# A change to a kernel

A Trainium2 kernel in Tile. Each change is traced through the code before it is run; then its result is given, and at the end why.

## The inputs

From the reference program:

~~~python
kernel_name = 'mk_adj_resnorm_d4_adj_256_0c1270'
~~~

The reference program's inputs, by name, type and shape:

~~~text
x: float32 [128, 128, 256]
adj: float32 [128, 128]
L0_gnn_W_lin: float32 [256, 256]
L0_gnn_W_val: float32 [256, 256]
L0_gnn_a: float32 [4, 64]
L0_gnn_W_out: float32 [256, 256]
L0_gnn_src: int32 [512]
L0_gnn_dst: int32 [512]
L1_gnn_W1: float32 [256, 512]
L1_gnn_W2: float32 [512, 1024]
L1_gnn_W3: float32 [1024, 256]
L2_gnn_W: float32 [3, 256, 256]
L2_gnn_bias: float32 [256]
L3_gnn_W1: float32 [512, 256]
L3_gnn_b1: float32 [512]
L3_gnn_g1: float32 [512]
L3_gnn_be1: float32 [512]
L3_gnn_W2: float32 [256, 512]
L3_gnn_b2: float32 [256]
L3_gnn_g2: float32 [256]
L3_gnn_be2: float32 [256]
~~~

## The kernel

This version passes the check below. Parts that the changes do not touch are left out, as marked.

~~~python
from contextlib import ExitStack
import concourse.bass as bass
import concourse.tile as tile
from concourse import mybir
from concourse.masks import make_identity
from concourse._compat import with_exitstack
F32 = mybir.dt.float32
I32 = mybir.dt.int32
BF16 = mybir.dt.bfloat16
AF = mybir.ActivationFunctionType
ALU = mybir.AluOpType
AX = mybir.AxisListType
PSUM = bass.MemoryType.PSUM
DRAM = bass.MemoryType.DRAM
SLOPE = 0.2
LOG_EPS = 1e-8
# ... lines 17 to 22 stand in the diff
    nc = tc.nc
    B, N, D = x.shape
    H, DH = a.shape
    E = src.shape[0]
    P = 128
    assert N == P and D == 2 * P and E == 4 * P and H * DH == D and DH == 64
    NE = E // P
    DC = D // P
    QB = 4
    NQ = B // QB
    R = QB * H
    F1, F2 = w1.shape[1], w2.shape[1]
    K1, K2 = F1 // P, F2 // P
# ... lines 36 to 40 left out
    def ctile(shape, name, dtype=F32, pool=const):
        return pool.tile(shape, dtype, tag=name, name=name)
    def ps(name):
        return psum.tile([P, 512], F32, tag="ps", name=name)
# ... lines 45 to 47 left out
    att_dram = [ctile([N * N + E, R], f"attd{q}", pool=dram) for q in range(2)]
    ident = ctile([P, P], "ident")
    make_identity(nc, ident)
    eps = ctile([P, 1], "eps")
    nc.vector.memset(eps, EPS)
    ones = ctile([P, P], "ones")
    nc.vector.memset(ones, 1.0)
# ... lines 55 to 62 left out
    def batch_norm(stats, c, vecs, scale, shift, slot):
# ... lines 64 to 67 left out
        nc.vector.tensor_scalar(t[:, 3:4], t[:, 0:1], b, b, op0=ALU.add, op1=ALU.subtract)
        nc.vector.reciprocal(t[:, 2:3], t[:, 2:3])
# ... lines 70 to 85 left out
    def norm_apply(pool, r, mv, sd):
        n = r.shape[1]
        rs = pool.tile([P, n], F32, tag="ln_rs", name="ln_rs", bufs=3)
        nc.vector.reciprocal(rs, sd)
# ... lines 90 to 95 left out
    with ExitStack() as phase:
        cst = phase.enter_context(tc.tile_pool(name="cst", bufs=1))
        class Quad:
            pe = None
        class Seven:
            def __init__(self, mm, part, out):
                self.mm, self.part, self.out = mm, part, out
            def p1(self):
                self.y = ps("y")
                self.mm(self.y, "A11", "B11", True)
                self.k1 = self.part(self.y, 0)
            def p5(self):
                self.z = ps("z")
                self.mm(self.z, "S1", "T1", True)
            def p2(self):
                x = ps("x")
                self.mm(x, "A12", "B21", True)
                self.out(0, 0, x, self.k1)
            def p6(self):
                self.mm(self.y, "S2", "T2", False)
                self.k2 = self.part(self.y, 1)
            def p7(self):
                self.mm(self.y, "S3", "T3", False)
                self.k3 = self.part(self.y, 2)
                self.out(1, 1, self.z, self.k3)
            def p4(self):
                self.mm(self.y, "A22", "T4", False)
                self.out(1, 0, self.y, None)
            def p3(self):
                self.mm(self.z, "S4", "B22", False)
                self.out(0, 1, self.z, self.k2)
# ... lines 127 to 137 left out
        quads = [Quad() for _ in range(NQ)]
        def cload(shape, name, ap, eng=None, dtype=F32, pool=cst):
# ... lines 140 to 142 left out
        ws = phase.enter_context(tc.tile_pool(name="ws", bufs=2))
        wk = phase.enter_context(tc.tile_pool(name="wk", bufs=2))
        def load_x(q, tag="xr", bufs=3, pool=wk):
            t = pool.tile([P, QB, D], F32, tag=tag, name=f"{tag}{q}", bufs=bufs)
            nc.sync.dma_start(t, x[q * QB:(q + 1) * QB].rearrange("b n d -> n b d"))
            return t
        quads[0].xr = load_x(0)
        wqv = cload([P, DC, 2 * D], "wqv", w_qv_t.rearrange("(c p) f -> p c f", p=P))
        a_sb = cload([P, N], "adj", adj)
        a_bc = ctile([P, D], "a_bc", pool=cst)
        wt_t = ctile([P, N], "wt_t", pool=cst)
        split_t = ctile([P, 2, N], "split_t", pool=cst)
        diag_bc = ctile([P, N], "diag_bc", pool=cst)
        ahat_t = ctile([P, N], "ahat_t", pool=cst)
        src_idx = ctile([P, NE], "src_idx", I32, cst)
        dst_idx = ctile([P, NE], "dst_idx", I32, cst)
        att_idx = ctile([P, NE], "att_idx", I32, cst)
        log_col = ctile([P, NE], "log_col", pool=cst)
        keep_f = ctile([R, E], "keep_f", BF16, cst)
# ... lines 162 to 167 stand in the diff
            copy = copy or nc.vector.tensor_copy
            s = quads[k]
            s.xts = []
            for j in range(0, QB, 2):
                pt = ps("pt").rearrange("p (b c n) -> p b c n", b=2, c=DC)
                for t in range(2):
                    for c in range(DC):
                        nc.tensor.transpose(pt[:, t, c, :], xg[:, j + t, c * P:(c + 1) * P], ident)
                xt = temp("xt").rearrange("p (b c n) -> p b c n", b=2, c=DC)
                copy(xt, pt)
                s.xts.append(xt)
        def values(k, i, copy=None, qt=None, xv=None):
            copy = copy or nc.vector.tensor_copy
            s = quads[k]
            if i == 0:
                s.qt = wk.tile([P, QB, D], F32, tag="xb", name=f"qt{k}", bufs=1) if qt is None else qt
                s.xv = ws.tile([P, QB, D], F32, tag="xv", name=f"xv{k}", bufs=3) if xv is None else xv
            pq = ps("pq")
            for c in range(DC):
                nc.tensor.matmul(pq, s.xts[i // 2][:, i % 2, c, :], wqv[:, c, :], start=(c == 0), stop=(c == DC - 1))
            nc.scalar.copy(s.qt[:, i, :], pq[:, :D])
            copy(s.xv[:, i, :], pq[:, D:])
            if i == QB - 1 and k > 0:
                spill(k)
# ... lines 192 to 195 left out
        def weight_blocks(w, t):
            b = {f"B{c + 1}{h + 1}": w[:, c, h * 256:(h + 1) * 256] for c in range(2) for h in range(2)}
            b.update(T1=b["B12"], T2=t[:, 0], T3=t[:, 1], T4=t[:, 2])
            sums_b(b, b)
            return b
# ... lines 201 to 215 left out
        def queries(k, room):
            s = quads[k]
            s.qt = wk.tile([P, QB, D], F32, tag="xb", name=f"qt{k}", bufs=1)
            s.xv = ws.tile([P, QB, D], F32, tag="xv", name=f"xv{k}", bufs=3)
            a = node_blocks(s.xts, room)
            def part(bank, i):
                nc.scalar.copy(room[2 + i], bank)
                return room[2 + i]
            def out(row, col, bank, kept_):
                to = (s.qt, s.xv)[col][:, 2 * row:2 * row + 2, :].rearrange("p b d -> p (b d)")
                if kept_ is None:
                    nc.scalar.copy(to, bank)
                else:
                    nc.vector.tensor_add(to, bank, kept_)
            return Seven(node_product(a, queries.blocks), part, out)
        def gather(k):
            quads[k].z = {c: z_buffer(k, c) for c in range(NE - 1)}
            for t in range(2):
                for c in range(NE - 1):
                    gather_one(k, t, c)
        def z_buffer(k, c):
            return ws.tile([P, QB * D], F32, tag="zs", name=f"zs{k}_{c}", bufs=NE - 1)
        def gather_one(k, t, c):
            s = quads[k]
            idx, op = ((src_idx, ALU.bypass), (dst_idx, ALU.add))[t]
# ... lines 241 to 249 stand in the diff
            for c in range(NE):
                pz = ps("pz")
                nc.tensor.matmul(pz, onehot[:, c * P:(c + 1) * P], s.qt[:, 2 * h:2 * h + 2, :], start=True, stop=True)
                nc.scalar.copy(s.z[c][:, h * 512:(h + 1) * 512], pz)
        def sorted_scores(k, perm, chunks=range(NE)):
            s = quads[k]
            if 0 in chunks:
                s.pe = ps("pe")
            for c in chunks:
                nc.tensor.matmul(s.pe[:R, :], s.es[:, c, :], perm[:, c, :], start=(c == 0), stop=(c == NE - 1))
# ... lines 260 to 266 stand in the diff
            nc.vector.tensor_mul(z3, z3, a_bc.unsqueeze(1).to_broadcast([P, QB, D]))
            nc.vector.reduce_sum(s.es[:, c, :], z.rearrange("p (r d) -> p r d", d=DH), axis=AX.X)
            if weight is not None:
                nc.vector.tensor_scalar(s.es[:, c, :], s.es[:, c, :], weight[:, c:c + 1], None, op0=ALU.add)
            elif c == NE - 1:
# ... lines 272 to 313 stand in the diff
            return wk.tile([P, R * N], F32, tag="adc", name="adc", bufs=1)
        def by_row(k, j, copy=None):
            s = quads[k]
            if j == 0:
                s.adc = adc_tile().rearrange("p (r s) -> p r s", r=R)
            (copy or nc.scalar.copy)(s.adc[:, j * H:(j + 1) * H, :],
                                     s.ad.rearrange("p (s r) -> p r s", r=R)[:, j * H:(j + 1) * H, :])
        def aggregate(k):
            s = quads[k]
            s.yts = yts = []
            for j in range(0, QB, 2):
                py = ps("py").rearrange("p (b c n) -> p b c n", b=2, c=DC)
                for t in range(2):
                    for dc in range(DC):
                        for h in range(2):
                            r0 = (j + t) * H + dc * 2 + h
                            d0 = dc * P + h * DH
                            nc.tensor.matmul(py[h * DH:(h + 1) * DH, t, dc, :], s.xv[:, j + t, d0:d0 + DH], s.adc[:, r0, :],
                                             start=True, stop=True, tile_position=(0, h * DH))
                yt = temp("yt").rearrange("p (b c n) -> p b c n", b=2, c=DC)
                nc.scalar.copy(yt, py)
                yts.append(yt)
        def stage_a(k):
            s = quads[k]
            yts = s.yts
            for j in range(0, QB, 2):
                po = ps("po").rearrange("p (b d) -> p b d", d=D)
                for t in range(2):
                    for dc in range(DC):
                        nc.tensor.matmul(po[:, t, :], yts[j // 2][:, t, dc, :], wo[:, dc, :],
                                         start=(dc == 0), stop=(dc == DC - 1))
                xj = s.xr[:, j:j + 2, :]
                nc.vector.tensor_add(xj, xj, po)
                layer_norm(wk, xj)
        def mix1(k, j):
            s = quads[k]
            pm = ps("pm").rearrange("p (b c n) -> p b c n", b=2, c=DC)
            for t in range(2):
                for dc in range(DC):
                    nc.tensor.matmul(pm[:, t, dc, :], s.xr[:, j + t, dc * P:(dc + 1) * P], wt_t,
                                     start=True, stop=True)
            mx = temp("mx").rearrange("p (b c n) -> p b c n", b=2, c=DC)
            nc.scalar.copy(mx, pm)
            if j == 0:
                s.mx = {}
                s.h1 = {}
                s.m2 = m2_tile().rearrange("p (t c b n) -> p t c b n", t=7, c=2, b=2)
            s.mx[j] = mx
        def first(k, i):
            s = quads[k]
            ph = ps("ph")
            for dc in range(DC):
                nc.tensor.matmul(ph, s.mx[i // 2 * 2][:, i % 2, dc, :], w1_sb[:, dc, :],
# ... lines 367 to 371 left out
        def first_seven(k):
            s = quads[k]
            room = room_of("adc", 4)
            a = node_blocks([s.mx[0], s.mx[2]], room)
            def part(bank, i):
                to = room[2 + i % 2]
                nc.scalar.copy(to, bank)
                return to
            def out(row, col, bank, kept_):
                h1 = temp("h1")
                if kept_ is not None:
                    nc.vector.tensor_add(h1, bank, kept_)
                nc.scalar.activation(h1, bank if kept_ is None else h1, AF.Relu)
                for t in range(2):
                    for c in range(2):
                        s.h1[2 * row + t, 2 * col + c] = h1[:, (2 * t + c) * P:(2 * t + c + 1) * P]
            return Seven(node_product(a, first_seven.blocks), part, out)
        B11, B21, B22, T1, T2, T3, T4 = range(7)
        def m2_tile():
            return wk.tile([P, 7 * 2 * 2 * N], F32, tag="m2", name="m2", bufs=1)
        def mix2(k, i):
            s = quads[k]
            pm = ps("pm2").rearrange("p (r c n) -> p r c n", r=2, n=N)
            for c in range(K1):
                nc.tensor.matmul(pm[:, c // 2, c % 2, :], s.h1[i, c], wt_t, start=True, stop=True)
            m2 = [s.m2[:, t, :, i % 2, :] for t in range(7)]
            if i < 2:
                nc.vector.tensor_copy(s.m2[:, B11:B21 + 1, :, i, :], pm)
                return
            nc.scalar.copy(m2[B22], pm[:, 1])
            nc.vector.tensor_sub(m2[T1], pm[:, 0], m2[B11])
            nc.vector.tensor_sub(m2[T3], m2[B22], pm[:, 0])
# ... lines 404 to 407 left out
        def second_sums():
            blocks = {"A11": w2_sb[:, :2, :512], "A12": w2_sb[:, 2:, :512], "A21": w2_sb[:, :2, 512:],
                      "A22": w2_sb[:, 2:, 512:], "S1": w2_s[:, 0], "S2": w2_s[:, 1], "S4": w2_s[:, 2]}
            blocks["S3"] = blocks["A21"]
            sums_a(blocks, blocks)
            second.blocks = blocks
        def second(k, between):
            s = quads[k]
            s.h2 = [wk.tile([P, 2, QB, N], F32, tag="h2", name=f"h2_{g}", bufs=4) for g in range(4)]
            y, z, x = [None] * 2, [None] * 2, [None] * 2
            p1, u2, u3 = [None] * 2, [None] * 2, [None] * 2
            def product(bank, g, blk_a, blk_b):
                new = bank[g] is None
                if new:
                    bank[g] = ps("ph2").rearrange("p (i b n) -> p i b n", i=2, b=2)
                wa = second.blocks[blk_a]
# ... lines 424 to 430 left out
            def keep(to, g, name):
                to[g] = temp(name).rearrange("p (i b n) -> p i b n", i=2, b=2)
                nc.scalar.copy(to[g], y[g])
# ... lines 434 to 437 left out
            def relu(g, row, col, src_=None):
                h = block(g, row, col)
                nc.scalar.activation(h, h if src_ is None else src_, AF.Relu)
            def after(i):
                for f in between.get(i, ()):
                    f()
            product(y, 0, "A11", B11)
            keep(p1, 0, "p1")
            after(0)
            product(y, 1, "A11", B11)
            keep(p1, 1, "p1")
            after(1)
            product(x, 0, "A12", B21)
            total(0, 0, 0, x, p1)
# ... lines 452 to 462 left out
            total(1, 0, 0, x, p1)
# ... lines 464 to 491 left out
        def third(k, j):
            s = quads[k]
            p3 = ps("p3")
            for t in range(2):
                for f in range(K2):
                    if f == K2 // 2:
                        yield
                    nc.tensor.matmul(p3[:, t * D:(t + 1) * D], s.h2[f // 2][:, f % 2, j + t, :], w3_sb[:, f, :],
                                     start=(f == 0), stop=(f == K2 - 1))
                if t == 0:
                    yield
            s3 = temp("s3")
            nc.scalar.copy(s3, p3)
            if j == 0:
                s.s3 = {}
            s.s3[j] = s3
        def third_mix(k, j):
            s = quads[k]
            po = ps("po1")
            nc.tensor.matmul(po, wt_t, s.s3[j], start=True, stop=True)
            xj = s.xr[:, j:j + 2, :]
            nc.vector.tensor_add(xj, xj, po.rearrange("p (b d) -> p b d", d=D))
            s.mv = norm_stats(wk, xj)
        def third_norm(k, j):
            s = quads[k]
            xj = s.xr[:, j:j + 2, :]
            norm_apply(wk, xj, s.mv, norm_root(wk, s.mv))
            if j == 0:
                s.xb = wk.tile([P, QB, D], F32, tag="xb", name=f"xb{k}", bufs=1)
            nc.gpsimd.tensor_add(s.xb[:, j:j + 2, :], xj, bias.unsqueeze(1).to_broadcast([P, 2, D]))
        def stage_e(k):
            s = quads[k]
            mss, po, pt = {}, None, None
            def mix(i):
                nonlocal pt
                ms = wk.tile([P, 3 * DC * N], F32, tag="ms", name="ms").rearrange("p (k c n) -> p k c n", k=3, c=DC)
                pm = ps("pm3").rearrange("p (c k n) -> p c k n", c=DC, k=2)
# ... lines 529 to 531 left out
                nc.scalar.copy(ms[:, 1:3].rearrange("p k c n -> p c k n"), pm)
                pt = ps("pt3")[:, :DC * N].rearrange("p (c n) -> p c n", c=DC)
                for dc in range(DC):
                    nc.tensor.transpose(pt[:, dc, :], s.xr[:, i, dc * P:(dc + 1) * P], ident)
                nc.vector.tensor_mul(ms[:, 0], pt, diag_bc.unsqueeze(1).to_broadcast([P, DC, N]))
                mss[i] = ms
            def prod(i):
                nonlocal po
                if i % 2 == 0:
                    po = ps("po2").rearrange("p (b d) -> p b d", d=D)
# ... lines 542 to 549 left out
            yield
            prod(0)
            yield
            mix(2)
            prod(1)
            yield
            mix(3)
            layer_norm(wk, s.xr[:, 0:2, :])
            prod(2)
            yield
            prod(3)
            layer_norm(wk, s.xr[:, 2:4, :])
            nc.sync.dma_start(x3_dram[k], s.xr.rearrange("p b d -> p (b d)"))
        def stage_f(k):
            s = quads[k]
            wide = [wk.tile([P, 3 * DC * N], F32, tag="ms", name="ag") for _ in range(DC)]
            ag = [w[:, :QB * N] for w in wide]
            s.spare = [w[:, QB * N:] for w in wide]
            pas = [ps("pa") for _ in range(DC)]
# ... lines 569 to 572 left out
            for dc, pa in enumerate(pas):
                nc.scalar.copy(ag[dc], pa)
            s.ag = ag
        def hidden_sums():
            blocks = {f"A{o + 1}{h + 1}": l3w1[:, h, o * 256:(o + 1) * 256] for o in range(2) for h in range(2)}
            for i in range(4):
                blocks[f"S{i + 1}"] = l3w1_s[:, i]
            sums_a(blocks, blocks)
            hidden.blocks = blocks
# ... lines 582 to 584 left out
        def hidden(k, room):
# ... lines 586 to 591 left out
            def mm(bank, i, j, new):
                for f in range(2):
                    nc.tensor.matmul(bank[:, f * half:(f + 1) * half], hidden.blocks[i][:, f * P:(f + 1) * P], b[j],
                                     start=new and f == 0, stop=f == 1, skip_group_check=True)
            def part(bank, i):
                nc.scalar.copy(room[1 + i], bank)
                return room[1 + i]
            def out(row, col, bank, kept_):
                to = zt[:, 2 * row:2 * row + 2, col * half:(col + 1) * half]
                bank = bank.rearrange("p (f n) -> p f n", f=2)
                if kept_ is None:
                    nc.scalar.copy(to, bank)
# ... lines 604 to 611 left out
        def hidden_last(k, c):
# ... lines 613 to 615 left out
            ph = ps("ph3")
# ... lines 617 to 622 left out
        cst2 = phase.enter_context(tc.tile_pool(name="cst2", bufs=1))
        wo = ctile([P, DC, D], "wo", pool=cst2)
        w1_sb = ctile([P, DC, F1], "w1", pool=cst2)
        w1_s = ctile([P, 3, F1 // 2], "w1_s", pool=cst2)
# ... lines 627 to 635 left out
        def scratch(name, dtype=F32):
            if not halves_left:
                t = wk.tile([P, 2, E], F32, tag="h2", name=name, bufs=4)
                halves_left.extend((t[:, 1], t[:, 0]))
            t = halves_left.pop()
            return t if dtype == F32 else t.bitcast(dtype)
        def run(*parts):
            for p in parts:
                p()
        def iteration(k):
            a, c, b, e, g = k - 1, k, k + 1, k + 2, k + 3
            has_c, has_b, has_e, has_g = c < NQ, b < NQ, e < NQ, g < NQ
            if has_b and b > 2:
                quads[b].xr = load_x(b)
            if has_c:
                late_sums(c)
            parts = quads[a].layer2 if a > 0 else iter(())
            for _ in range(3):
                next(parts, None)
            if has_e:
                score(e, 0)
# ... lines 657 to 664 stand in the diff
                if has_b:
                    for j, i in enumerate((1, 3, 8, 10)):
                        between[i].append(lambda j=j: by_row(b, j))
                if has_g:
                    between[11].append(lambda: values_in(g, quads[g].xg))
                second(c, between)
            if has_g and g + 1 < NQ:
# ... lines 672 to 677 stand in the diff
            if not has_c:
# ... lines 679 to 691 stand in the diff
                q.p7()
            run(h.p2, h.p6)
            next(steps, None)
# ... lines 695 to 701 stand in the diff
            run(h.p4, h.p3)
            hidden_stats(a)
            if has_g:
# ... lines 705 to 711 stand in the diff
                attention(e)
                scatter(e)
            rest = third(c, 2)
            if not has_b:
                next(rest)
                third_mix(c, 0)
                third_norm(c, 0)
                for _ in rest:
                    pass
                third_mix(c, 2)
                third_norm(c, 2)
                quads[c].layer2 = stage_e(c)
                next(quads[c].layer2)
                return
            mix1(b, 0)
            mix1(b, 2)
            third_mix(c, 0)
            next(rest)
            w = first_seven(b)
            third_norm(c, 0)
            next(rest)
            run(w.p1, w.p5, w.p2)
            next(rest)
            w.p6()
            next(rest, None)
            w.p7()
            third_mix(c, 2)
            w.p4()
            w.p3()
            third_norm(c, 2)
            quads[c].layer2 = stage_e(c)
            next(quads[c].layer2)
            for i in range(QB):
                mix2(b, i)
# ... lines 746 to 800 stand in the diff
            for t, ap in ((0, src), (1, dst)):
                nc.scalar.dma_start(cols_i[:, t, :], ap.rearrange("(c p) -> p c", p=P))
            for t, ap in ((0, src), (1, dst)):
                nc.scalar.dma_start(rows_i[t], bass.AP(tensor=ap.tensor, offset=ap.offset, ap=[[0, P], [1, E]]))
            nc.scalar.dma_start(a_bc, bass.AP(tensor=a.tensor, offset=a.offset, ap=[[0, P], [1, D]]))
            pos = scratch("pos")
            nc.gpsimd.iota(pos, pattern=[[1, E]], base=0, channel_multiplier=0,
                           allow_small_or_imprecise_dtypes=True)
            small = [wk.tile([P, NE], F32, tag=f"small{i}", name=f"small{i}", bufs=1) for i in range(8)]
            pos_col, key_col, rank, pair_col, count, again, picked, weight = small
            nc.gpsimd.iota(pos_col, pattern=[[P, NE]], base=0, channel_multiplier=1,
                           allow_small_or_imprecise_dtypes=True)
            borrowed = m2_tile()
            zero = borrowed[:, :N * R]
            nc.gpsimd.memset(zero, 0.0)
            nc.vector.memset(keep_f, 0.0)
            nc.vector.memset(keep_b, 0.0)
            ends = wk.tile([P, 4, NE], F32, tag="ends", name="ends", bufs=1)
            nc.vector.tensor_copy(ends[:, :2, :], cols_i)
            nc.vector.scalar_tensor_tensor(key_col, ends[:, 0, :], float(E), pos_col, op0=ALU.mult, op1=ALU.add)
            adj_idx = wk.tile([P, NE], I32, tag="adj_idx", name="adj_idx", bufs=1)
            nc.vector.scalar_tensor_tensor(adj_idx, ends[:, 0, :], float(N), ends[:, 1, :], op0=ALU.mult, op1=ALU.add)
            onehot = scratch("onehot")
            nc.vector.tensor_scalar(onehot, rows_i[0], pos_col[:, 0:1], None, op0=ALU.is_equal)
            nc.vector.scalar_tensor_tensor(onehot, rows_i[1], pos_col[:, 0:1], onehot, op0=ALU.is_equal, op1=ALU.add)
            key_row = scratch("key_row")
            nc.vector.scalar_tensor_tensor(key_row, rows_i[0], float(E), pos, op0=ALU.mult, op1=ALU.add)
            less = scratch("less")
            for c in range(NE):
                nc.vector.tensor_scalar(less, key_row, key_col[:, c:c + 1], 0.0, op0=ALU.is_lt, op1=ALU.add,
# ... lines 831 to 834 left out
            src_wide = wk.tile([P, NE, R], F32, tag="src_wide", name="src_wide", bufs=1)
            nc.vector.tensor_copy(src_wide, ends[:, 0, :].unsqueeze(2).to_broadcast([P, NE, R]))
# ... lines 837 to 840 left out
            quads[1].xr = load_x(1)
            nc.sync.dma_start(wo, w_out_t.rearrange("(c p) f -> p c f", p=P))
            nc.sync.dma_start(att_dram[0][:N * N, :].rearrange("(t s) r -> t (s r)", s=N), zero)
            quads[2].xr = load_x(2)
            nc.sync.dma_start(w1_sb, w1.rearrange("(c p) f -> p c f", p=P))
            nc.sync.dma_start(att_dram[1][:N * N, :].rearrange("(t s) r -> t (s r)", s=N), zero)
            quads[3].xg = load_x(3, "xg", 1, ws)
# ... lines 848 to 857 left out
            quads[0].z = {c: z_buffer(0, c) for c in range(NE - 1)}
            quads[0].z[NE - 1] = z2[:, 0, :]
            values_in(0, quads[0].xr, nc.scalar.copy)
            for h in range(2):
                for i in range(2):
                    values(0, 2 * h + i, nc.scalar.copy,
                           xv=borrowed[:, N * R:N * R + QB * D].rearrange("p (b d) -> p b d", d=D))
                ends_sum(0, h, onehot)
            pair_row = scratch("pair_row")
            nc.vector.scalar_tensor_tensor(pair_row, rows_i[1], float(N), rows_i[0], op0=ALU.mult, op1=ALU.add)
            nc.vector.scalar_tensor_tensor(pair_col, ends[:, 1, :], float(N), ends[:, 0, :], op0=ALU.mult, op1=ALU.add)
            same = scratch("same")
            for c in range(NE):
                nc.vector.tensor_scalar(same, pair_row, pair_col[:, c:c + 1], 0.0, op0=ALU.is_equal, op1=ALU.add,
# ... lines 872 to 875 left out
            nc.vector.scalar_tensor_tensor(weight, picked, LOG_EPS, count, op0=ALU.add, op1=ALU.mult)
            nc.scalar.activation(weight, weight, AF.Ln)
            nc.vector.scalar_tensor_tensor(ends[:, 3, :], again, DROP, weight, op0=ALU.mult, op1=ALU.add)
            nc.vector.scalar_tensor_tensor(weight, pos_col, float(N * N), pair_col, op0=ALU.add, op1=ALU.subtract)
            nc.vector.tensor_mul(weight, weight, again)
            nc.vector.tensor_add(ends[:, 2, :], weight, pair_col)
            pc = ps("pcol")[:, :NE * 4].rearrange("p (c t) -> p c t", t=4)
# ... lines 883 to 887 left out
            pr = ps("src_row")
            for c in range(NE):
                nc.tensor.matmul(pr[:R, :], src_wide[:, c, :], perm[:, c, :], start=(c == 0), stop=(c == NE - 1))
            src_row = scratch("src_row")
            nc.scalar.copy(src_row[:R, :], pr[:R, :])
            values_in(1, quads[1].xr, nc.scalar.copy)
            for c in range(2):
                score(0, c, ends[:, 3, :])
                values(1, 2 * c, nc.scalar.copy)
                values(1, 2 * c + 1, nc.scalar.copy)
            nc.vector.tensor_tensor(keep_f[:, 1:], src_row[:R, 1:], src_row[:R, :E - 1], op=ALU.is_equal)
            nc.vector.tensor_tensor(keep_b[:, :E - 1], src_row[:R, 1:], src_row[:R, :E - 1], op=ALU.is_equal)
            for rs, kp in ((reset_f, keep_f), (reset_b, keep_b)):
                nc.vector.tensor_scalar(rs, kp, 1.0, BIG, op0=ALU.subtract, op1=ALU.mult)
            for c in range(2, NE):
                score(0, c, ends[:, 3, :])
            sorted_scores(0, perm, range(NE - 1))
            sorted_columns((0, 1))
# ... lines 906 to 982 stand in the diff
            for k in range(1, NQ + 1):
                iteration(k)
    with ExitStack() as phase:
        bufs = phase.enter_context(tc.tile_pool(name="bufs", bufs=1))
        cst = phase.enter_context(tc.tile_pool(name="cst3", bufs=1))
        keep = phase.enter_context(tc.tile_pool(name="keep", bufs=1))
        wk = phase.enter_context(tc.tile_pool(name="wk3", bufs=2))
        st2 = ctile([P, DC, NQ, 6], "st2", pool=cst)
        NZ, NT = 8, 4
        def buf(name, tag="zbuf"):
            return bufs.tile([P, 2 * QB * N], F32, tag=tag, name=name, bufs=NZ if tag == "zbuf" else NT)
        def load_z(q):
            if q == NQ - 1:
                return [kept["z"][:, 2 * h:2 * h + 2, :] for h in range(2)]
            z = [buf(f"zl{q}_{h}").rearrange("p (c n) -> p c n", c=2) for h in range(2)]
# ... lines 998 to 1002 left out
        diag2 = ctile([P, DC, P], "diag2", pool=cst)
        shift_bc = ctile([P, D], "shift_bc", pool=cst)
        wide = ctile([P, DC, P], "wide", pool=cst)
# ... lines 1006 to 1008 left out
        def spread(o):
            nc.vector.tensor_scalar(wide[:, o, :], ident, sh2[:, o:o + 1], None, op0=ALU.mult)
            nc.vector.tensor_scalar(diag2[:, o, :], ident, sc2[:, o:o + 1], None, op0=ALU.mult)
        with tc.manual_schedule(engines=None):
            ws_ = ctile([P, 4, 2, P], "l3w2_s", pool=cst)
# ... lines 1014 to 1021 left out
            def plain(q, z, jobs, last=False):
                ag = out_tile(q)
                po = [ps("po3") for _ in range(DC)]
# ... lines 1025 to 1034 left out
            class Pair:
                pass
# ... lines 1037 to 1062 left out
            def kept_copy(d, name):
                t = bufs.tile([P, QB * N], F32, tag="part", name=name, bufs=3)
                nc.scalar.copy(t, d.y)
                return t
            def result(d, o, t, bank=None, part=None):
                ag = outs[d.q + t][:, o, :]
                if bank is None:
                    nc.scalar.copy(ag, d.y)
# ... lines 1071 to 1077 left out
            def pair(d, old, new):
                if d:
                    d.y, d.x, d.zb = ps("y3"), ps("x3p"), ps("z3")
# ... lines 1081 to 1083 left out
                    d.p1 = kept_copy(d, "p1_3")
# ... lines 1085 to 1096 left out
                if d:
# ... lines 1098 to 1103 left out
                    result(d, 0, 0, d.x, d.p1)
# ... lines 1105 to 1118 left out
            for q in range(0, NQ - 2, 2):
                if q + 2 < NQ - 2:
                    pairs.append(begin(q + 2))
# ... lines 1122 to 1124 left out
                pair(pairs[d], pairs[d - 1] if d else None, pairs[d + 1] if d + 1 < n else None)
            for c in range(K3):
                relu(z_last, c)
            pair(None, pairs[-1], None)
            plain(NQ - 2, z_last, [(o, c) for o in range(DC) for c in range(K3)], True)
            x3s, sums, mvs, coefs = {}, {}, {}, {}
# ... lines 1131 to 1134 left out
            def scaled(q):
                ag = outs[q]
                pt = [ps("pt3").rearrange("p (b d) -> p b d", d=D) for _ in range(2)]
                for o in range(DC):
                    if q > 0:
                        halves(q, o, ag)
                    for j in range(2):
                        nc.tensor.transpose(pt[0][:, j, o * P:(o + 1) * P], ag[:, o, j * N:(j + 1) * N], ident)
                if q == 0:
                    pr = ps("shift_ps")[:, :D]
                    nc.tensor.matmul(pr, ones, wide.rearrange("p o n -> p (o n)"), start=True, stop=True)
                    nc.scalar.copy(shift_bc, pr)
# ... lines 1147 to 1151 left out
                nc.tensor.matmul(pt[1], ident, x3s[q][:, 2:, :], start=False, stop=True, skip_group_check=True)
# ... lines 1153 to 1203 left out
def kernel(**inputs):
# ... lines 1205 to 1234 left out
    for name, a in given.items():
        a = _np.ascontiguousarray(a)
        arrays[f"in_{name}_dram"] = a
        args.append(nc.dram_tensor(f"in_{name}_dram", a.shape, _mybir.dt.from_np(a.dtype), kind="ExternalInput").ap())
# ... lines 1239 to 1243 left out
~~~

## The check

Each version is built for the chip and then run in the instruction-level simulator with its race detector on. The run must end, and the outputs must be finite and agree with the reference within bounds. A version can fail by a data race, a semaphore race, a deadlock, NaN or inf, wrong values, a read of memory that it has not written, or a refusal by the build. The simulator fills memory that was never written with NaN and refuses most reads of bytes that still belong to an earlier tile. Tile gives a tile its slot at its first write; tiles of one tag take their slots in the order in which the code first writes them, while other ready work may be reordered; a deadlock over slots is found when the kernel is built.

## Change 1, to the kernel above

~~~diff
--- before.py
+++ after.py
@@ -17,6 +17,7 @@
 EPS = 1e-5
 BIG = 1e38
 DROP = -1e30
+GAP = 32
 @with_exitstack
 def gnn_stack(ctx: ExitStack, tc: tile.TileContext, x, adj, w_qv_t, a, w_out_t, src, dst,
               w1, w2, w3, l2_w, l2_bias, l3_w1_t, l3_b1, l3_g1, l3_be1, l3_w2_t, l3_b2, l3_g2, l3_be2, out):
@@ -162,6 +163,10 @@
         keep_b = ctile([R, E], "keep_b", BF16, cst)
         reset_f = ctile([R, E], "reset_f", BF16, cst)
         reset_b = ctile([R, E], "reset_b", BF16, cst)
+        scores = ctile([P, NE, GAP], "scores", pool=cst)
+        pair = ctile([GAP + R, E], "pair", pool=cst)
+        nc.vector.memset(scores, 0.0)
+        nc.vector.memset(pair, 0.0)
         def temp(name):
             return wk.tile([P, 512], F32, tag="t", name=name, bufs=6)
         def values_in(k, xg, copy=None):
@@ -241,9 +246,10 @@
             nc.gpsimd.indirect_dma_start(out=s.z[c], out_offset=None, in_=s.qd,
                                          in_offset=bass.IndirectOffsetOnAxis(ap=idx[:, c:c + 1], axis=0),
                                          compute_op=op)
-        def gather_last(k):
-            quads[k].z[NE - 1] = z_buffer(k, NE - 1)
-            for t in range(2):
+        def gather_last(k, steps=range(2)):
+            if 0 in steps:
+                quads[k].z[NE - 1] = z_buffer(k, NE - 1)
+            for t in steps:
                 gather_one(k, t, NE - 1)
         def ends_sum(k, h, onehot):
             s = quads[k]
@@ -260,7 +266,7 @@
         def score(k, c, weight=None):
             s = quads[k]
             if c == 0:
-                s.es = ws.tile([P, NE, R], F32, tag="es", name=f"es{k}", bufs=1)
+                s.es = scores[:, :, :R]
             z = s.z[c]
             nc.vector.scalar_tensor_tensor(z, z, SLOPE, z, op0=ALU.mult, op1=ALU.max)
             z3 = z.rearrange("p (b d) -> p b d", d=D)
@@ -272,42 +278,45 @@
                 nc.vector.tensor_add(s.es, s.es, log_col.unsqueeze(2).to_broadcast([P, NE, R]))
         def softmax_parts(k):
             s = quads[k]
-            pe = s.pe
-            if pe is None:
-                pe = ps("pe")
+            f, m = pair[:R], wk.tile([R, E], F32, tag="m", name="m", bufs=1)
+            rows = s.pe[:R, :] if s.pe is not None else None
+            if rows is None:
+                rows = f
+                pe = ps("pe")[:, :P]
+                nc.tensor.transpose(pe, scores.rearrange("p c r -> p (c r)"), ident)
                 for c in range(NE):
-                    nc.tensor.transpose(pe[:R, c * P:(c + 1) * P], s.es[:, c, :], ident)
-            f = wk.tile([R, E], F32, tag="f", name="f", bufs=1)
-            nc.vector.tensor_tensor_scan(f, reset_f, pe[:R, :], initial=0.0, op0=ALU.add, op1=ALU.max)
+                    nc.scalar.copy(f[:, c * P:(c + 1) * P], pe[c * GAP:c * GAP + R, :])
             yield
-            m = wk.tile([R, E], F32, tag="m", name="m", bufs=1)
-            nc.vector.tensor_tensor_scan(m[:, ::-1], reset_b[:, ::-1], f[:, ::-1], initial=0.0,
+            nc.vector.tensor_tensor_scan(m, reset_f, rows, initial=0.0, op0=ALU.add, op1=ALU.max)
+            yield
+            nc.vector.tensor_tensor_scan(m[:, ::-1], reset_b[:, ::-1], m[:, ::-1], initial=0.0,
                                          op0=ALU.add, op1=ALU.max)
             yield
-            nc.vector.tensor_sub(f, pe[:R, :], m)
+            nc.vector.tensor_sub(f, rows, m)
+            yield
             nc.scalar.activation(f, f, AF.Exp)
             yield
             nc.vector.tensor_tensor_scan(m, keep_f, f, initial=0.0, op0=ALU.mult, op1=ALU.add)
             yield
-            nc.vector.tensor_tensor_scan(m[:, ::-1], keep_b[:, ::-1], m[:, ::-1], initial=0.0,
+            nc.vector.tensor_tensor_scan(pair[GAP:, ::-1], keep_b[:, ::-1], m[:, ::-1], initial=0.0,
                                          op0=ALU.mult, op1=ALU.max)
-            s.ex, s.den = f, m
         def attention(k):
             s = quads[k]
-            pa = ps("pat")[:, :2 * NE * R].rearrange("p (s c r) -> p s c r", s=2, c=NE)
-            for i, t in ((0, s.ex), (1, s.den)):
-                for c in range(NE):
-                    nc.tensor.transpose(pa[:, i, c, :], t[:, c * P:(c + 1) * P], ident[:R, :R])
+            pa = ps("pat")[:, :NE * (GAP + R)].rearrange("p (c r) -> p c r", c=NE)
+            for c in range(NE):
+                nc.tensor.transpose(pa[:, c, :], pair[:, c * P:(c + 1) * P], ident[:GAP + R, :GAP + R])
             rden = wk.tile([P, NE, R], F32, tag="rden", name="rden", bufs=1)
-            nc.vector.reciprocal(rden, pa[:, 1])
+            nc.vector.reciprocal(rden, pa[:, :, GAP:])
             s.at = wk.tile([P, NE, R], F32, tag="at", name="at", bufs=1)
-            nc.vector.tensor_mul(s.at, rden, pa[:, 0])
-        def scatter(k):
+            nc.vector.tensor_mul(s.at, rden, pa[:, :, :R])
+        def scatter(k, between=None):
             s = quads[k]
             ad = att_dram[k % 2]
             for c in range(NE):
                 nc.gpsimd.indirect_dma_start(out=ad, out_offset=bass.IndirectOffsetOnAxis(ap=att_idx[:, c:c + 1], axis=0),
                                              in_=s.at[:, c, :], in_offset=None)
+                if between:
+                    between(c)
             s.ad = wk.tile([P, N * R], F32, tag="ad", name=f"ad{k}", bufs=1)
             nc.sync.dma_start(s.ad, ad[:N * N, :].rearrange("(t s) r -> t (s r)", s=N))
         def adc_tile():
@@ -657,8 +666,11 @@
                 gather_last(e)
             for _ in parts:
                 pass
+            steps = softmax_parts(e) if has_e else iter(())
             if has_c:
                 between = {i: [] for i in range(14)}
+                between[11].append(lambda: next(steps, None))
+                between[12] += [lambda: next(steps, None)] * 2
                 if has_e:
                     for c_, i in enumerate((0, 2, 7)):
                         between[i].append(lambda c_=c_: score(e, c_ + 1))
@@ -672,6 +684,7 @@
                 quads[g + 1].xg = load_x(g + 1, "xg", 1, ws)
             if has_c:
                 room = room_of("m2", 7)
+            next(steps, None)
             if has_g:
                 q = queries(g, room[:5])
             stage_f(a)
@@ -679,13 +692,12 @@
                 for i in range(K3):
                     hidden_last(a, i)
                 return
-            steps = softmax_parts(e) if has_e else iter(())
-            next(steps, None)
             h = hidden(a, room[5:] + room[2:4])
             if has_g:
-                run(q.p1, q.p5, q.p2)
-                next(steps, None)
-                q.p6()
+                q.p1()
+            next(steps, None)
+            if has_g:
+                run(q.p5, q.p2, q.p6)
             run(h.p1, h.p5)
             next(steps, None)
             if has_g:
@@ -695,7 +707,6 @@
             if has_g:
                 run(q.p4, q.p3)
                 spill(g)
-            next(steps, None)
             h.p7()
             if has_b:
                 aggregate(b)
@@ -705,7 +716,6 @@
                 gather(g)
             if has_b:
                 stage_a(b)
-            next(steps, None)
             for _ in third(c, 0):
                 pass
             if has_e:
@@ -746,55 +756,54 @@
         def iteration_0():
             late_sums(0)
             between = {i: [] for i in range(14)}
-            steps = softmax_parts(1)
-            for i in range(5):
-                between[i].append(lambda: next(steps, None))
-            between[5] = [lambda: attention(1), lambda: scatter(1)]
-            between[6] = [lambda: score(2, 0), lambda: gather_last(2)]
-            for c, i in ((1, 8), (2, 10)):
+            between[0] = [lambda: score(2, 0), lambda: gather_last(2, range(1))]
+            between[3] = [lambda: attention(1), lambda: scatter(1), lambda: gather_last(2, range(1, 2))]
+            for c, i in ((1, 2), (2, 5)):
                 between[i].append(lambda c=c: score(2, c))
             second(0, between)
             gather(3)
+            rest = third(0, 0)
+            next(rest)
+            first_seven.blocks = weight_blocks(w1_sb, w1_s)
+            for j in range(QB):
+                by_row(1, j, nc.vector.tensor_copy if j % 2 else None)
+            next(rest)
+            aggregate(1)
             score(2, NE - 1)
-            first_seven.blocks = weight_blocks(w1_sb, w1_s)
+            next(rest)
+            stage_a(1)
+            for _ in rest:
+                pass
+            steps = softmax_parts(2)
+            for _ in range(5):
+                next(steps)
+            third_mix(0, 0)
+            rest = third(0, 2)
+            next(rest)
+            third_norm(0, 0)
+            mix1(1, 0)
+            mix1(1, 2)
+            next(rest)
+            w = first_seven(1)
+            for _ in steps:
+                pass
+            run(w.p1, w.p5, w.p2)
+            next(rest)
+            attention(2)
+            scatter(2)
+            w.p6()
+            next(rest, None)
+            w.p7()
+            third_mix(0, 2)
+            w.p4()
+            w.p3()
+            third_norm(0, 2)
+            quads[0].layer2 = stage_e(0)
+            next(quads[0].layer2)
+            for i in range(QB):
+                mix2(1, i)
             queries.blocks = weight_blocks(wqv, wqv_s)
             hidden_sums()
-            for _ in third(0, 0):
-                pass
-            steps = softmax_parts(2)
-            next(steps)
-            for j in (0, 1):
-                by_row(1, j)
-            for _ in third(0, 2):
-                pass
-            next(steps)
-            for j in (2, 3):
-                by_row(1, j)
-            third_mix(0, 0)
-            third_norm(0, 0)
-            third_mix(0, 2)
-            third_norm(0, 2)
-            aggregate(1)
-            stage_a(1)
-            for _ in steps:
-                pass
-            parts = stage_e(0)
-            next(parts)
-            attention(2)
-            scatter(2)
-            mix1(1, 0)
-            mix1(1, 2)
-            next(parts)
-            w = first_seven(1)
-            run(w.p1, w.p5, w.p2)
-            next(parts)
-            w.p6()
-            next(parts)
-            w.p7()
-            next(parts, None)
-            run(w.p4, w.p3)
-            for i in range(QB):
-                mix2(1, i)
         def start():
             cols_i = wk.tile([P, 2, NE], I32, tag="cols_i", name="cols_i", bufs=1)
             rows_i = [scratch(f"row_i{t}", I32) for t in range(2)]
@@ -906,77 +915,83 @@
             sorted_scores(0, perm, (NE - 1,))
             sorted_columns((2, 3))
             steps = softmax_parts(0)
-            for _ in range(3):
+            for _ in range(5):
                 next(steps)
             for t, to in enumerate((src_idx, dst_idx, att_idx, log_col)):
                 nc.vector.tensor_copy(to, pc[:, :, t])
             quads[1].z = {0: z2[:, 1, :], 1: z_buffer(1, 1), 2: z_buffer(1, 2), 3: z2[:, 0, :]}
             for c in range(NE):
                 gather_one(1, 0, c)
-            gather_one(1, 1, 0)
+            for _ in steps:
+                pass
             values_in(2, quads[2].xr, nc.scalar.copy)
             values(2, 0, nc.scalar.copy, qt=l3w1_s.rearrange("p t f -> p (t f)").rearrange("p (b d) -> p b d", d=D))
+            attention(0)
+            scatter(0, lambda c: gather_one(1, 1, c))
             mixing = scratch("mixing").rearrange("p (i n) -> p i n", i=4)
             adj_t, diag, an = (mixing[:, i, :] for i in range(3))
+            sums = wk.tile([P, 6], F32, tag="sums", name="sums", bufs=1)
             pr = ps("adjt_ps")[:, :N]
             nc.tensor.transpose(pr, a_sb, ident)
+            values(2, 1, nc.scalar.copy)
+            nc.vector.tensor_mul(diag, a_sb, ident)
             nc.vector.tensor_copy(adj_t, pr)
+            pr = ps("diag_ps")[:, :N]
+            nc.tensor.matmul(pr, ones, diag, start=True, stop=True)
             nc.vector.tensor_mul(wt_t, adj_t, adj_t)
             nc.gpsimd.affine_select(split_t[:, 0, :], adj_t, pattern=[[-1, N]], base=0, channel_multiplier=1,
                                     compare_op=ALU.is_gt, fill=0.0)
             nc.gpsimd.affine_select(split_t[:, 1, :], adj_t, pattern=[[1, N]], base=0, channel_multiplier=-1,
                                     compare_op=ALU.is_gt, fill=0.0)
-            nc.vector.tensor_mul(diag, a_sb, ident)
-            pr = ps("diag_ps")[:, :N]
-            nc.tensor.matmul(pr, ones, diag, start=True, stop=True)
             nc.vector.tensor_copy(diag_bc, pr)
-            values(2, 1, nc.scalar.copy)
-            for _ in steps:
-                pass
-            attention(0)
-            scatter(0)
-            for c in range(1, NE):
-                gather_one(1, 1, c)
-            for i in (2, 3):
-                values(2, i, nc.scalar.copy)
             nc.vector.tensor_add(an, a_sb, ident)
-            sums = wk.tile([P, 6], F32, tag="sums", name="sums", bufs=1)
             nc.vector.tensor_mul(diag, an, ident)
             nc.vector.reduce_sum(sums[:, 0:1], an, axis=AX.X)
             nc.vector.reduce_sum(sums[:, 1:2], diag, axis=AX.X)
+            values(2, 2, nc.scalar.copy)
             pr = ps("col_ps")[:, :1]
             nc.tensor.matmul(pr, an, ones[:, 0:1], start=True, stop=True)
             nc.vector.tensor_add(sums[:, 2:3], sums[:, 0:1], pr)
             nc.vector.tensor_sub(sums[:, 3:4], sums[:, 2:3], sums[:, 1:2])
+            values(2, 3, nc.scalar.copy)
             nc.scalar.activation(sums[:, 4:5], sums[:, 3:4], AF.Sqrt)
+            values_in(3, quads[3].xg, nc.scalar.copy)
+            quads[4].xg = load_x(4, "xg", 1, ws)
+            score(1, 0)
             dinv = sums[:, 5:6]
             nc.vector.reciprocal(dinv, sums[:, 4:5])
             nc.vector.tensor_scalar(diag, an, dinv, None, op0=ALU.mult)
+            values(3, 0, nc.scalar.copy)
             pr = ps("half_ps")[:, :N]
             nc.tensor.transpose(pr, diag, ident)
+            score(1, 1)
             nc.vector.tensor_scalar(ahat_t, pr, dinv, None, op0=ALU.mult)
-            second_sums()
-            values_in(3, quads[3].xg, nc.scalar.copy)
-            quads[4].xg = load_x(4, "xg", 1, ws)
-            score(1, 0)
-            for i in range(QB):
+            for i in range(1, QB):
                 values(3, i, nc.scalar.copy)
             for j in range(QB):
                 by_row(0, j, nc.vector.tensor_copy if j % 2 else None)
             aggregate(0)
-            score(1, 1)
+            gather(2)
+            score(1, 2)
             stage_a(0)
-            score(1, 2)
+            score(1, NE - 1)
             mix1(0, 0)
             mix1(0, 2)
-            gather(2)
             first(0, 0)
             first(0, 1)
-            score(1, NE - 1)
+            steps = softmax_parts(1)
+            next(steps)
             for i in range(QB):
                 if i > 0 and i + 1 < QB:
                     first(0, i + 1)
+                if i < 2:
+                    next(steps)
                 mix2(0, i)
+            next(steps)
+            second_sums()
+            next(steps)
+            for _ in steps:
+                pass
         with tc.manual_schedule(engines=None):
             start()
             iteration_0()
~~~

### Trace

1. The diff in order.
 - `GAP = 32` is a new constant.
 - `scores` [128, 4, 32] and `pair` [48, 512] are new fp32 tiles in `cst`, both memset to 0.
 - `gather_last` takes `steps`.
 - `score` sets `s.es = scores[:, :, :R]`; the `es` tag goes.
 - `softmax_parts` does one full transpose into a `ps` bank, makes four copies into `pair[:R]`, scans in `m`, and writes the last scan into `pair[GAP:]`. Tag `f` goes.
 - `attention` does four transposes of 48 rows.
 - `scatter` takes `between`.
 - `iteration` creates `steps` before `second` and moves its `next` calls.
 - `iteration_0` is rewritten: scores of 2, `third`, `first_seven`, and `stage_e(0)` stored in `layer2`.
 - `start` is reordered: scatter 0 interleaved with gathers, softmax of 1 finished there.

2. Shapes. H * DH = 256 and DH = 64 give H = 4, R = 16, NE = 4. `scores` as `p (c r)` is 128 columns, so its transpose fills [128, 128] of a bank. Chunk c lies at partitions 32c to 32c+15, for starts 0, 32, 64, 96. ScalarE may read PSUM, and each copy takes its partitions from dim 0. Columns 16 to 31 of each chunk hold the memset's zeros, so nothing unwritten enters the transpose.

3. The scan into `pair[GAP:]` reads `keep_b` and `m`, both starting at partition 0, so its two SBUF inputs share a quadrant; only the output starts in quadrant 1. The Trainium skill's VectorE page ties the hang to two SBUF inputs starting in different quadrants, which does not occur here. Rows 16 to 31 of `pair` are zero by memset. In `attention`, 4 * 48 = 192 fp32 columns are 768 bytes, inside one 2 KiB bank. `pa[:, :, GAP:]` is 16 wide, as is `rden`, and `tensor_mul` has one PSUM input.

4. For k = 0, does `rows` still hold the sorted scores? `rows = s.pe[:R, :]` is the bank filled by `sorted_scores`; `f` is first written by `tensor_sub(f, rows, m)`. For k ≥ 1, `rows = f`, and the scans write `m`, so the scores survive until the in-place subtraction. The arithmetic is unchanged.

5. Could one persistent `scores` be overwritten early? `sorted_scores(0, ...)` precedes `score(1, 0)`. `score(1, NE - 1)` precedes the first `next` of `softmax_parts(1)`, whose transpose precedes `score(2, 0)` in between[0]. `score(2, NE - 1)` precedes `softmax_parts(2)`, and `score(3, 0)` comes in `iteration(1)`. Tile orders the later writes behind those reads, so this closes.

6. Could `pair` be overwritten before `attention` reads it? Softmax and attention alternate: attention(0) before softmax(1), attention(1) in between[3] before softmax(2), attention(2) before `iteration(1)`. This closes too.

7. Does the generator finish? It has six yields, so seven `next` calls finish it. In `iteration`: one at between[11], two at between[12], one after `room`, one after `q.p1`, one after `h.p1, h.p5`, and one after `h.p2, h.p6`. That is seven, before `attention(e)`. The calls of `after(12)` are in left-out lines; `between` has keys 0 to 13. In `start`, five calls and a draining loop finish softmax(0); softmax(1) gets 1 + 2 + 1 + 1 calls and a drain; softmax(2) gets five and a drain.

8. `third(0, 0)` has three yields: three `next` calls and the drain write `s3[0]` before `third_mix(0, 0)`. `third(0, 2)` gets four calls, the last being `next(rest, None)`, before `third_mix(0, 2)`. `third_norm(0, 0)` uses `s.mv` before the second mix replaces it. PSUM: `p3`, two `pm`, y, z, x and `pat` are seven banks from `p3` to its copy, so the bank count does not show a cycle.

9. `gather_last(2, range(1))` writes `z[3]` by bypass and `range(1, 2)` adds afterwards; `score(2, NE - 1)` reads it after `second`. The adds of `gather_one(1, 1, c)` follow `gather_one(1, 0, c)`. Each pair touches the same tile, so Tile inserts the completion wait.

10. Next, `stage_e(0)`. The old `iteration_0` had `parts = stage_e(0)`, with four `next(parts)` calls and then `next(parts, None)`. The printed end of `stage_e` runs: yield, prod(0), yield, mix(2) and prod(1), yield, mix(3), layer_norm and prod(2), yield, prod(3), layer_norm, and then `nc.sync.dma_start(x3_dram[k], ...)`. That is four yields and a fifth call, so the old code ran it to its end, DMA included.

11. The new `iteration_0` has `quads[0].layer2 = stage_e(0)` and a single `next(quads[0].layer2)`. Who runs the other four parts? `iteration(1)` has `a, c, b, e, g = k - 1, k, ...`, so a = 0. Its line is `parts = quads[a].layer2 if a > 0 else iter(())`. No hunk touches that line: the nearest starts at `gather_last(e)` below it. With a = 0, `parts` is empty, and the three `next(parts, None)` and `for _ in parts: pass` do nothing.

12. Does another line resume it? `iteration(2)` has a = 1 and takes `quads[1].layer2`, set at the end of `iteration(1)`. The last trip, k = NQ, takes `quads[NQ - 1].layer2`. Nothing printed reads `quads[0].layer2` again. So prod(0) to prod(3), mix(2), mix(3), both layer norms and the store to `x3_dram[0]` are never emitted for quad 0.

13. What reads the missing bytes? `stage_f(0)` runs with `quads[0].xr` still at its third-stage value; those bytes are written, but wrong for this stage. The last phase multiplies `x3s[q]` for each q, including q = 0 (`if q == 0` in `scaled`). The loads into `x3s` are in left-out lines, but the only printed writer of `x3_dram[k]` is the end of `stage_e`. With that store gone, the read for q = 0 meets DRAM that nobody wrote.

14. Weighing. The softmax layout, the shared tiles and the step counts hold. The unfinished `stage_e(0)` is certain on every schedule. Its finite effect through `stage_f(0)` would be wrong values at the output comparison, but the read of never-written `x3_dram[0]` comes first, before any output is complete. It may surface as an unwritten read or as NaN in the output; the root is the unwritten read, so that is the forecast.

Verdict before the run: it reads memory that it has not written, or goes out of bounds (chance of passing: 4 in 100).

### Result

The version produced NaN or inf.

~~~text
NonfiniteError: x3d0_63 has 131072 nan elements, 100%
~~~

## Trying a fix

Steps 11 to 13 found it: `x3d0_63` is most likely `x3_dram[0]`, and 131072 is P * QB * D = 128 * 4 * 256, the whole store that ends `stage_e(0)`. The `a > 0` guard must go, so that `iteration(1)` drains `quads[0].layer2`.

~~~diff
--- before.py
+++ after.py
@@ -659,5 +659,5 @@
             if has_c:
                 late_sums(c)
-            parts = quads[a].layer2 if a > 0 else iter(())
+            parts = quads[a].layer2
             for _ in range(3):
                 next(parts, None)
~~~

With a = 0 the three `next` calls and the draining loop now emit the rest of `stage_e(0)`, its store included, before `stage_f(0)`. `iteration_0` sets `layer2` first, and k starts at 1, so the attribute always exists. The added work takes `ms` and `ps` slots in the order that later iterations already use. The remaining risk is a slot cycle or a wrong value that the NaN hid, in left-out lines; both look small. Chance of passing: 87 in 100.

The patched version passed the check.

The pass bears out the cause: with the suspended `stage_e(0)` finished in `iteration(1)`, the NaN is gone and no second fault shows; the patched version was not run on a chip. The patch cures the fault by emitting the missing work, adds no order beyond it and gives up no part of the change. Draining `quads[0].layer2` at the end of `iteration_0` is another place to mend, but would lose the intended interleaving with `iteration(1)`.

## Why change 1 failed

The deciding rule comes from the code: the part of a generator that is never resumed emits no instructions. Before the change the same guard was harmless, because `iteration_0` drained `stage_e(0)` itself with five calls. A chip would be harmed too, since the work and the store are absent from the program; it would use stale DRAM bytes (not run).

The trace in hindsight. Steps 10 to 12 decided the case and hold: five calls before the change, one after it, and the empty iterator at a = 0.

Step 14 is false in how the fault shows: "the root is the unwritten read, so that is the forecast". The run reported NaN elements in `x3d0_63` rather than a refused read; step 14 had named NaN only as a possible surface, and in the output. Its root holds: the simulator fills memory that was never written with NaN.

Step 13 rested partly on left-out lines, the loads into `x3s`. The patched version passes with the softmax layout, the shared `scores` and `pair`, and the step counts unchanged, so this check found no fault in what steps 2 to 9 examined. Step 8's PSUM count rested on an unseen pool size; the build accepted it.

To carry over. When a change leaves a generator suspended for a later iteration to finish, evaluate the consumer's guard at its first trip and count the calls through to the generator's end.
